# Reordering of the per-step work on the vector, scalar and tensor engines in the first edge phase (phase A), with a wait on the shared transpose bank adjusted

A Trainium2 kernel in raw Bass, reviewed for correctness before it was run.

## The reference

~~~python
import numpy as np
import jax
import jax.numpy as jnp
def _softmax(x, axis=-1):
    return jax.nn.softmax(x, axis=axis)
def _gelu(x):
    return jax.nn.gelu(x, approximate=True)
def _silu(x):
    return jax.nn.silu(x)
def _sigmoid(x):
    return jax.nn.sigmoid(x)
def _layernorm(x, axis=-1, eps=1e-05):
    m = jnp.mean(x, axis=axis, keepdims=True)
    v = jnp.var(x, axis=axis, keepdims=True)
    return (x - m) / jnp.sqrt(v + eps)
def _scatter_add(tgt, idx, src, axis=0):
    return tgt.at[idx].add(src)
def _segment_sum(src, seg, n):
    return jax.ops.segment_sum(src, seg, n)
kernel_name = 'mk_gnn_resnorm_d2_gnn_r64_44184e'
def setup_inputs(seed: int=0):
    np.random.seed(seed)
    _w = jnp.asarray
    def _rec_inputs():
        import jax
        import jax.numpy as jnp
        _gk = jax.random.key(seed)
        x = -0.000202 + 1 * jax.random.normal(jax.random.fold_in(_gk, 1), (100000, 128), jnp.float32)
        src = jax.random.randint(jax.random.fold_in(_gk, 2), (25000,), 0, 100000, jnp.int32)
        dst = jnp.minimum((100000 * jax.random.uniform(jax.random.fold_in(_gk, 3), (25000,)) ** 2.0).astype(jnp.int32), 99999)
        _o = jnp.argsort(dst, stable=True)
        src = src[_o]
        dst = dst[_o]
        return (x, src, dst)
    x, src, dst = _rec_inputs()
    def _L0_gnn_setup():
        import jax, jax.numpy as jnp
        import numpy as np
        N_NODES = 50000
        N_EDGES = 9375
        D_IN = 128
        D_OUT = 128
        key = jax.random.key(seed)
        k1, k2, k3, k4 = jax.random.split(key, 4)
        x = jax.random.normal(k1, (N_NODES, D_IN), dtype=jnp.float32)
        edge_index = jax.random.randint(k2, (2, N_EDGES), 0, N_NODES, dtype=jnp.int64)
        W1 = jax.random.normal(k3, (2 * D_IN, D_OUT), dtype=jnp.float32) * (1.0 / np.sqrt(2 * D_IN))
        b1 = jnp.zeros((D_OUT,), dtype=jnp.float32)
        W2 = jax.random.normal(k4, (D_OUT, D_OUT), dtype=jnp.float32) * (1.0 / np.sqrt(D_OUT))
        b2 = jnp.zeros((D_OUT,), dtype=jnp.float32)
        return {'x': x, 'edge_index': edge_index, 'W1': W1, 'b1': b1, 'W2': W2, 'b2': b2}
    _L0_gnn_all = _L0_gnn_setup()
    _L0_gnn_in = {k: v for k, v in _L0_gnn_all.items() if k in ('W1', 'b1', 'W2', 'b2')}
    del _L0_gnn_all
    def _L1_gnn_setup():
        import jax, jax.numpy as jnp
        import numpy as np
        N_NODES = 50000
        N_EDGES = 12500
        D_IN = 128
        D_OUT = 128
        key = jax.random.key(seed)
        ks = jax.random.split(key, 8)
        x = jax.random.normal(ks[0], (N_NODES, D_IN), dtype=jnp.float32)
        edge_index = jax.random.randint(ks[1], (2, N_EDGES), 0, N_NODES, dtype=jnp.int64)
        s = 1.0 / np.sqrt(D_IN)
        so = 1.0 / np.sqrt(D_OUT)
        W1 = jax.random.uniform(ks[2], (D_IN, D_OUT), jnp.float32, -s, s)
        b1 = jax.random.uniform(ks[3], (D_OUT,), jnp.float32, -s, s)
        W2 = jax.random.uniform(ks[4], (D_OUT, D_OUT), jnp.float32, -so, so)
        b2 = jax.random.uniform(ks[5], (D_OUT,), jnp.float32, -so, so)
        Wres = jax.random.uniform(ks[6], (D_IN, D_OUT), jnp.float32, -s, s)
        bres = jax.random.uniform(ks[7], (D_OUT,), jnp.float32, -s, s)
        return {'x': x, 'edge_index': edge_index, 'W1': W1, 'b1': b1, 'W2': W2, 'b2': b2, 'Wres': Wres, 'bres': bres}
    _L1_gnn_all = _L1_gnn_setup()
    _L1_gnn_in = {k: v for k, v in _L1_gnn_all.items() if k in ('W1', 'b1', 'W2', 'b2', 'Wres', 'bres')}
    del _L1_gnn_all
    return {'x': x, 'src': src, 'dst': dst, 'L0_gnn_W1': _L0_gnn_in['W1'], 'L0_gnn_b1': _L0_gnn_in['b1'], 'L0_gnn_W2': _L0_gnn_in['W2'], 'L0_gnn_b2': _L0_gnn_in['b2'], 'L1_gnn_W1': _L1_gnn_in['W1'], 'L1_gnn_b1': _L1_gnn_in['b1'], 'L1_gnn_W2': _L1_gnn_in['W2'], 'L1_gnn_b2': _L1_gnn_in['b2'], 'L1_gnn_Wres': _L1_gnn_in['Wres'], 'L1_gnn_bres': _L1_gnn_in['bres']}
def reference(x, src, dst, L0_gnn_W1, L0_gnn_b1, L0_gnn_W2, L0_gnn_b2, L1_gnn_W1, L1_gnn_b1, L1_gnn_W2, L1_gnn_b2, L1_gnn_Wres, L1_gnn_bres):
    import jax
    import jax.numpy as jnp
    def _L0_gnn_ref(x, edge_index, W1, b1, W2, b2):
        import jax, jax.numpy as jnp
        import numpy as np
        N_NODES = 50000
        N_EDGES = 9375
        D_IN = 128
        D_OUT = 128
        row, col = (edge_index[0], edge_index[1])
        x_col = x[col]
        feat = jnp.concatenate([x_col, x[row] - x_col], axis=-1)
        h = jax.nn.relu(feat @ W1 + b1)
        messages = h @ W2 + b2
        out = jax.ops.segment_max(messages, col, num_segments=x.shape[0])
        out = jnp.where(jnp.isneginf(out), jnp.zeros_like(out), out)
        return out
    def _L1_gnn_ref(x, edge_index, W1, b1, W2, b2, Wres, bres):
        import jax, jax.numpy as jnp
        import numpy as np
        N_NODES = 50000
        N_EDGES = 12500
        D_IN = 128
        D_OUT = 128
        src = edge_index[0]
        dst = edge_index[1]
        agg = jax.ops.segment_sum(x[src], dst, num_segments=x.shape[0])
        h = x + agg
        h = jnp.maximum(h @ W1 + b1, 0.0) @ W2 + b2
        res = x @ Wres + bres
        return res + h
    edge_index = jnp.stack([src, dst])
    x = _layernorm(x + _L0_gnn_ref(x, edge_index, L0_gnn_W1, L0_gnn_b1, L0_gnn_W2, L0_gnn_b2), axis=-1)
    x = _layernorm(x + _L1_gnn_ref(x, edge_index, L1_gnn_W1, L1_gnn_b1, L1_gnn_W2, L1_gnn_b2, L1_gnn_Wres, L1_gnn_bres), axis=-1)
    return x
_drawn_inputs = setup_inputs
def setup_inputs(seed=0):
    import zlib
    import numpy as np
    out = dict(_drawn_inputs(seed))
    spreads = {'L0_gnn_b1': (0.0, 0.32), 'L0_gnn_b2': (0.0, 0.1)}
    factors = {'L1_gnn_b1': 3.307}
    for name, (base, spread) in spreads.items():
        noise = np.random.default_rng([zlib.crc32(name.encode()), seed]).standard_normal(out[name].shape)
        drawn = base * np.exp(spread * noise) if base else spread * noise
        out[name] = jnp.asarray(drawn.astype(out[name].dtype))
    for name, factor in factors.items():
        out[name] = (out[name] * factor).astype(out[name].dtype)
    return out
~~~

## The kernel before

This version passed the check below.

Parts that the change does not touch are left out, as marked.

~~~python
from contextlib import ExitStack
import concourse.bass as bass
from concourse import mybir
FP32 = mybir.dt.float32
BF16 = mybir.dt.bfloat16
FP16 = mybir.dt.float16
I32 = mybir.dt.int32
ALU = mybir.AluOpType
ACT = mybir.ActivationFunctionType
AX = mybir.AxisListType
P = 128
EPS = 1e-5
TILES = 4
ROWS = TILES * P
SLOTS = 4
BIG = 1 << 21
LOWEST = -3.0e38
PART = 512
def gnn_program(nc, x, src, dst, e_w1, e_b1, e_w2, e_b2, w1, b1, w2, b2, wres, bres, out):
    N, D = x.shape
    E = src.shape[0]
    UNITS = -(-N // ROWS)
    BODIES = UNITS // SLOTS
    assert UNITS == BODIES * SLOTS and N % 32 == 0 and (UNITS * ROWS - N) % TILES == 0
    GROUPS = -(-E // ROWS)
    OF_PARITY = [len(range(q, GROUPS, 2)) for q in range(2)]
    ETILES = GROUPS * TILES
    FULL = E // P
    REST = E - FULL * P
    STEPS = GROUPS + 3
    HEAD = 8
    FIRST_A = HEAD + STEPS
    A_STEPS = 4
    A_UNITS = GROUPS // A_STEPS
    A_LAST = FIRST_A + A_UNITS
    BORDER = A_LAST + STEPS - GROUPS
    FIRST_B = BORDER + SLOTS
    FIRST_C = FIRST_B + STEPS
    SRC_FIRST = GROUPS
    LAST = BODIES - 1
    XD_SLOTS = 2 * SLOTS
    FLIGHT = 16
    EVEN = 16
    PART_ROWS = (FULL - P) // EVEN * EVEN
    EARLY = GROUPS // 2 + 1
    assert FIRST_C + SLOTS < UNITS and D == P and N <= PART * PART
    ctx = ExitStack()
    with ctx:
        def sb(name, shape, dt=FP32):
            return ctx.enter_context(nc.sbuf_tensor(name, shape, dt))
        def ps(name):
            return ctx.enter_context(nc.psum_tensor(name, [P, ROWS], FP32))
        def sem(name):
            return ctx.enter_context(nc.semaphore(name))
        def sems(name, n):
            return [sem(f"{name}{i}") for i in range(n)]
        x1e_table = nc.dram_tensor("x1e_table", [2 * GROUPS * ROWS, D], FP32, kind="Internal").ap()
        x1eT_spill = nc.dram_tensor("x1eT_spill", [P, GROUPS * ROWS], FP32, kind="Internal").ap()
        src_dram = nc.dram_tensor("src_dram", [ETILES, P], FP32, kind="Internal").ap()
        mask_dram = nc.dram_tensor("mask_dram", [2, ETILES, P], BF16, kind="Internal").ap()
# ... lines 61 to 81 left out
        WHOLE = E // ROWS
        assert WHOLE % SLOTS == 0
        WHOLE_TILES = FULL - WHOLE * TILES
        LATE = WHOLE - SLOTS
# ... lines 86 to 185 left out
        xt_done = sem("xt_done")
        x1eT_done = sem("x1eT_done")
        spilled = sems("spilled", 2)
        tabled = sems("tabled", 2)
# ... lines 190 to 200 left out
        SRC_IDX_STEP = 2
        WEIGHT_STEPS = SRC_IDX_STEP + 7
        SRC_STEP = WEIGHT_STEPS + 2
        SCAT_STEP = WEIGHT_STEPS + 4
        MASK_STEP = WEIGHT_STEPS + 6
        IDX_STEP = WEIGHT_STEPS + 7
        PARTS_STEP = IDX_STEP + 4
        SETUP_STEPS = PARTS_STEP + 1
        BODY_SHIFT = (SLOTS * ROWS).bit_length() - 1
        assert SLOTS * ROWS == 1 << BODY_SHIFT
        HALF = P * P
        A_ROWS, B_ROWS, Y_ROWS = slice(0, TILES), slice(TILES, 2 * TILES), slice(2 * TILES, 3 * TILES)
# ... lines 213 to 269 left out
        def _(sp):
# ... lines 271 to 339 left out
            def spill(g):
                if is_group(g):
                    wait(sp, x1eT_done, g + 1)
                    sp.dma_start(x1eT_spill[:, g * ROWS:(g + 1) * ROWS], x1eT[:, g % 2, :]).then_inc(spilled[g % 2], 16)
            def lead_a():
# ... lines 345 to 407 left out
        def _(pool):
# ... lines 409 to 423 left out
            SRC, DST, SCAT, PLACE = range(4)
# ... lines 425 to 486 left out
        def _(dve):
# ... lines 488 to 541 left out
            def compare(g):
                if is_group(g):
                    r = g % SLOTS
                    dve.wait_ge(src_loaded[r], 16 * (g // SLOTS + 1))
                    wait(dve, pos_done, g - SLOTS + 1)
                    v.tensor_scalar(steps[:, r, 0, :], src_bc[:, r, :], first[:, 0:1], None, ALU.is_ge)
                    v.tensor_scalar(steps[:, r, 1, :], src_bc[:, r, :], first[:, 1:2], None,
                                    ALU.is_ge).then_inc(steps_done, 1)
            def find(g):
                if is_group(g):
                    q = g % 2
                    dve.wait_ge(cand_done, g + 1)
                    wait(dve, pos_done, g - 1)
                    v.tensor_tensor(match[:, q, :], psE[q][:, :], src_bc[:, g % SLOTS, :],
                                    ALU.is_equal).then_inc(match_done, 1)
            def keep_places(g):
                if is_group(g):
                    dve.wait_ge(pos_done, g + 1)
                    v.tensor_copy(places[:, g * TILES:(g + 1) * TILES, :],
                                  psE[2 + g % 2][:, 0:2 * TILES]
                                  .rearrange("p (n c) -> p n c", c=2)).then_inc(places_done, 1)
            def lead_s():
                dve.wait_ge(s_above, 48)
                v.tensor_tensor(deltas[:, :, :, :].rearrange("p a h j -> p a (h j)"), parts, parts_above,
                                ALU.subtract).then_inc(s_deltas, 1)
            def step_s(s, n):
                compare(s)
                norm1_scale(n + 1)
                find(s - 2)
                norm1_var(n + 2)
                norm1_stats(n + 3)
                recip(n)
                keep_places(s - 3)
            def lead_a():
                dve.wait_ge(places_done, GROUPS)
                dve.wait_ge(s_own, 1)
                v.tensor_copy(own_row, idx[:, 3, 0:ETILES]).then_inc(s_place, 1)
                dve.wait_ge(s_place, 1)
                v.scalar_tensor_tensor(out=to_match, in0=places[:, :, 0], scalar=-float(P), in1=own_row, op0=ALU.add,
                                       op1=ALU.subtract).then_inc(s_place, 1)
                dve.wait_ge(s_place, 2)
                v.tensor_tensor(to_match, to_match, places[:, :, 1], ALU.mult).then_inc(s_place, 1)
                dve.wait_ge(s_place, 3)
                v.tensor_tensor(idx[:, 3, 0:ETILES], to_match, own_row, ALU.add).then_inc(s_place, 1)
                copy_xs(0)
            def copy_xs(g):
                if is_group(g):
                    dve.wait_ge(ts_done, g + 1)
                    wait(dve, eh_done, g - 1)
                    v.tensor_copy(xsT[:, g % 2, :], psE[0][:, :]).then_inc(xsT_done, 1)
            def xs_stats(g):
                if is_group(g):
                    for t in range(TILES):
                        await_landing(dve, src_number(g) + t)
                    stats(bn_x, group_rows(g), bnx_done)
            def xs_var(g):
                if is_group(g):
                    dve.wait_ge(bnx_done, g + 1)
                    for t in range(TILES):
                        last = v.bn_aggr(mv_e[:, (g + 1) % 2, TILES + t, :], bn_x[:, t, :])
                    last.then_inc(varx_done, 1)
            def both_recip(s):
                if is_joint(s):
                    part = joint(s)
                    dve.wait_ge(stde_done, s)
                    v.reciprocal(rs_e[:, s % 2, part], sd_e[:, s % 2, part]).then_inc(rstde_done, 1)
            def scale_z(s):
                g = s - 2
                if is_group(g):
                    q = g % 2
                    dve.wait_ge(rstde_done, s)
                    wait(dve, xt_done, g - 1)
                    wait(dve, tabled[q], 16 * (g // 2))
                    v.tensor_tensor(tiles(x1e_rows[:, q, :]), tiles(psE[3][:, :]),
                                    rs_e[:, s % 2, 0:TILES].unsqueeze(2).broadcast_to([P, TILES, P]),
                                    ALU.mult).then_inc(x1e_done, 1)
            def segment_max(g):
                if is_group(g):
                    q = g % 2
                    dve.wait_ge(mask_loaded[q], 16 * (g // 2 + 1))
                    dve.wait_ge(m_done, g + 1)
                    wait(dve, max_done, g)
                    v.tensor_tensor_scan(scanT[:, q, :], mask[:, q, :], psE[2][:, :],
                                         0.0 if g == 0 else scanT[:, 1 - q, ROWS - 1:ROWS],
                                         ALU.add, ALU.max).then_inc(max_done, 1)
            def residual0(g):
                if is_group(g):
                    q = g % 2
                    dve.wait_ge(max_done, g + 1)
                    dve.wait_ge(xdT_done, g + 1)
                    wait(dve, bt_done, g - 1)
                    v.scalar_tensor_tensor(out=zT[:, q, :], in0=scanT[:, q, :], scalar=bias_cols[:, 1:2],
                                           in1=xdT[:, q, :], op0=ALU.add, op1=ALU.add).then_inc(zT_done, 1)
            def step_a(s, n, h):
                both_recip(s)
                scale_z(s)
                segment_max(s - 1)
                residual0(s - 1)
                xs_stats(s)
                xs_var(s)
                copy_xs(s + 1)
                if n is not None:
                    if h == 0:
                        norm1_scale(n + 1)
                    if h == 1:
                        norm1_var(n + 2)
                    if h == 2:
                        norm1_stats(n + 3)
                    if h == A_STEPS - 1:
                        recip(n)
            def segment_sum(g):
                if is_group(g):
                    q = g % 2
                    dve.wait_ge(maskb_loaded[q], 16 * (g // 2 + 1))
                    dve.wait_ge(zt_done, g + 1)
                    wait(dve, sum_done, g)
                    v.tensor_tensor_scan(zsT_sum[:, q, :], mask[:, q, :], psE[0][:, :],
                                         0.0 if g == 0 else zsT_sum[:, 1 - q, ROWS - 1:ROWS],
                                         ALU.mult, ALU.add).then_inc(sum_done, 1)
            def add_dst(g):
                if is_group(g):
                    q = g % 2
                    dve.wait_ge(x1eT_loaded[q], 16 * (g // 2 + 1))
                    dve.wait_ge(sum_done, g + 1)
                    wait(dve, we_done, g - 1)
                    v.tensor_tensor(sumT[:, q, :], zsT_sum[:, q, :], x1eT[:, q, :], ALU.add).then_inc(hsum_done, 1)
            def lead_b():
                dve.wait_ge(eh_done, GROUPS)
            def step_b(s, n):
                norm1_scale(n + 1)
                norm1_var(n + 2)
                norm1_stats(n + 3)
                segment_sum(s)
                add_dst(s)
                recip(n, is_group(s - 2))
                finish(n - 3)
            v.memset(eps_col[:, :], EPS)
            v.memset(place_w[:, 1:2], 1.0)
            v.memset(place_w[:, 2:3], float(P))
            v.memset(place_w[:, 3:4], 0.0)
            v.memset(parts_above[0:1, :, 0:P], 0.0)
            dve.wait_ge(s_rown, 1)
            v.tensor_copy(place_w[:, 0:1], row_number[:, :])
            dve.wait_ge(s_is, 16 * 4)
            link(v.tensor_copy(idx_f[:, 0, :, :], idx_in[:, 0, :, :]))
            norm1_stats(0)
            norm1_var(0)
            dve.wait_ge(s_pe, 1)
            link(v.tensor_copy(idx[:, 0, :], psE[0][:, 0:2 * P]))
            assert step[0] == SRC_IDX_STEP
            norm1_stats(1)
            recip(-2)
            norm1_var(1)
            norm1_scale(0)
            recip(-1)
            dve.wait_ge(s_w, 16 * 11)
            dve.wait_ge(s_c, 1)
            v.tensor_tensor(wd[:, :], raw[:, W1A, :], raw[:, W1B, :], ALU.subtract)
            link(v.tensor_tensor(wtmp[:, 0, :], raw[:, RES, :], ident[:, :], ALU.add))
            norm1_scale(1)
            dve.wait_ge(s_pe, 2)
            v.tensor_copy(wc1[:, :], psE[2][:, 0:P])
            link(v.tensor_copy(wtmp[:, 1:3, :], psE[2][:, P:3 * P].rearrange("p (a b) -> p a b", a=2)))
            link(v.tensor_tensor(brow[:, 2, :], brow[:, 0, :], brow[:, 1, :], ALU.add))
            link(v.reduce_sum(bsum[:, 0:1], brow[:, 2, :], axis=AX.X))
            link(v.tensor_scalar(bsum[:, 1:2], bsum[:, 0:1], 1.0 / P, None, ALU.mult))
            link(v.tensor_scalar(brow[:, 2, :], brow[:, 2, :], bsum[:, 1:2], None, ALU.subtract))
            dve.wait_ge(s_pe, 3)
            v.tensor_copy(wc2[:, :], psE[3][:, P:2 * P])
            link(v.scalar_tensor_tensor(out=wcr[:, :], in0=brow[:, 2, :], scalar=1.0 / P, in1=psE[3][:, 0:P],
                                        op0=ALU.mult, op1=ALU.add))
            assert step[0] == WEIGHT_STEPS
            norm1_stats(2)
            def set_sources():
                dve.wait_ge(s_i, 16 * 18)
                link(v.tensor_copy(idx_f[:, 1:5, :, :], idx_in[:, 1:5, :, :]))
                v.tensor_scalar(first[:, :], idx_f[:, 2, :, 0], 1.0 / PART, 1.0, ALU.mult, ALU.add)
                link(v.tensor_scalar(src_value, idx_f[:, 0, :, :].rearrange("p h e -> p (h e)"), 1.0 / PART, 1.0,
                                     ALU.mult, ALU.add))
                assert step[0] == SRC_STEP
            def set_scatters():
                link(v.tensor_tensor(same[:, :, :], idx_f[:, 1, :, :], idx_f[:, 3, :, :], ALU.is_equal))
                link(v.scalar_tensor_tensor(out=idx_f[:, 2, :, :], in0=same[:, :, :], scalar=float(BIG),
                                            in1=idx_f[:, 2, :, :], op0=ALU.mult, op1=ALU.add))
                assert step[0] == SCAT_STEP
            def set_masks():
                link(v.tensor_tensor(same[:, :, :], idx_f[:, 1, :, :], idx_f[:, 4, :, :], ALU.is_equal))
                v.tensor_scalar(mask_rows[:, 0, :, :], same[:, :, :], 1.0, -LOWEST, ALU.subtract, ALU.mult)
                link(v.tensor_copy(mask_rows[:, 1, :, :], same[:, :, :]))
                assert step[0] == MASK_STEP
            def set_indices():
                dve.wait_ge(s_pe, 4)
                v.tensor_copy(idx[:, 1, :], psE[1][:, 0:2 * P])
                link(v.tensor_copy(idx[:, 2, :], psE[1][:, 2 * P:4 * P]))
                assert step[0] == IDX_STEP
# ... lines 737 to 766 left out
        def _(act):
# ... lines 768 to 776 left out
                    act.wait_ge(w1_done, n + 1)
                    wait(act, y_done, n - 1)
                    a.activation(hT[:, n % 2, :], psH[:, :], ACT.Relu, bias=bias_cols[:, 2:3]).then_inc(hT_done, 1)
            def copy_xT(n):
                if is_unit(n):
                    act.wait_ge(t_done, n + 1)
                    wait(act, y_done, n - 3)
                    a.activation(xT[:, n % SLOTS, :], psT[:, :], ACT.Copy, bias=1.0).then_inc(xT_done, 1)
            def squares(unused, rows, var, done):
                for t in range(TILES):
                    last = a.activation(unused[:, cut(t)], rows[:, cut(t)], ACT.Square, scale=P ** -0.5,
                                        accum_out=var[:, t, 1:2])
                last.then_inc(done, 1)
            def norm2_var(n):
                if is_unit(n):
                    act.wait_ge(y_done, n + 1)
                    squares(junk[:, 0, :], psY[n % 2], mv[:, (n + 3) % SLOTS, B_ROWS, :], var2_done)
            def root(n, y=False):
                part = roots_of(n, y)
                if is_unit(n + 2):
                    act.wait_ge(var1_done, n + 3)
                if is_unit(n - 3):
                    act.wait_ge(var2_done, n - 2)
                a.activation(sd[:, n % SLOTS, part], mv[:, n % SLOTS, part, 1], ACT.Sqrt,
                             bias=eps_col[:, 0:1]).then_inc(std_done, 1)
            def finish(n):
                if is_unit(n):
                    slot = (n + 3) % SLOTS
                    act.wait_ge(rstd_done, n + 6)
                    wait(act, stored[n % SLOTS], 16 * (n // SLOTS))
                    for t in range(TILES):
                        last = a.activation(o_rows[:, n % SLOTS, cut(t)], psY[n % 2][:, cut(t)], ACT.Copy,
                                            scale=rs[:, slot, TILES + t:TILES + t + 1])
                    last.then_inc(o_done, 1)
            def dense(n):
                norm2_var(n - 3)
                relu(n - 1)
                root(n)
                copy_xT(n)
                if n < FIRST_B:
                    finish(n - 3)
            def head(n):
                if n == 0:
                    copy_xT(0)
                    root(0)
                else:
                    dense(n)
            def nothing():
                pass
            def step_s(s, n):
                dense(n)
            def copy_xd(g):
                if is_group(g):
                    act.wait_ge(tx_done, g + 1)
                    wait(act, eh_done, g - 1)
                    wait(act, zT_done, g - 1)
                    a.copy(xdT[:, g % 2, :], psE[1][:, :]).then_inc(xdT_done, 1)
            def z_var(g):
                if is_group(g):
                    act.wait_ge(bt_done, g + 1)
                    squares(junk[:, 1, :], psE[3], mv_e[:, g % 2, 0:TILES, :], varz_done)
            def relu0(g):
                if is_group(g):
                    act.wait_ge(eh_done, g + 1)
                    wait(act, m_done, g - 1)
                    a.activation(ehT[:, g % 2, :], psE[0][:, :], ACT.Relu, bias=bias_cols[:, 0:1]).then_inc(ehT_done, 1)
            def both_roots(s):
                if is_joint(s):
                    part = joint(s)
                    if part.start == 0:
                        act.wait_ge(varz_done, s - 1)
                    if part.stop > TILES:
                        act.wait_ge(varx_done, s)
                    a.activation(sd_e[:, s % 2, part], mv_e[:, s % 2, part, 1], ACT.Sqrt,
                                 bias=eps_col[:, 0:1]).then_inc(stde_done, 1)
            def scale_xs(s):
                g = s - 1
                if is_group(g):
                    act.wait_ge(rstde_done, s)
                    act.wait_ge(tx_done, g + 1)
                    for t in range(TILES):
                        rows = edge_rows[:, cut(g * TILES + t)]
                        last = a.activation(rows, rows, ACT.Copy,
                                            scale=rs_e[:, s % 2, TILES + t:TILES + t + 1])
                    last.then_inc(scaled_done, 1)
            def copy_x1eT(g):
                if is_group(g):
                    q = g % 2
                    act.wait_ge(xt_done, g + 1)
                    wait(act, spilled[q], 16 * (g // 2))
                    a.activation(x1eT[:, q, :], psE[1][:, :], ACT.Copy, bias=1.0).then_inc(x1eT_done, 1)
            def lead_a():
                copy_xd(0)
            def step_a(s, n, h):
                scale_xs(s)
                relu0(s)
                copy_x1eT(s - 2)
                z_var(s - 1)
                both_roots(s + 1)
                copy_xd(s + 1)
                if n is not None:
                    if h == 0:
                        relu(n - 1)
                    if h == 1:
                        copy_xT(n)
                    if h == 2:
                        norm2_var(n - 3)
                        root(n)
                    if h == A_STEPS - 1:
                        finish(n - 3)
            def relu1(g):
                if is_group(g):
                    act.wait_ge(we_done, g + 1)
                    wait(act, ye_done, g - 1)
                    a.activation(eh2T[:, g % 2, :], psE[1][:, :], ACT.Relu, bias=bias_cols[:, 2:3]).then_inc(eh2_done, 1)
            def y_var(g, n):
                if is_group(g):
                    act.wait_ge(ye_done, g + 1)
                    squares(junk[:, 1, :], psE[2 + g % 2], mv[:, n % SLOTS, Y_ROWS, :], vary_done)
            def y_ready(g):
                if is_group(g):
                    act.wait_ge(vary_done, g + 1)
            def finish1(g, n):
                if is_group(g):
                    act.wait_ge(rstd_done, n + 3)
                    for t in range(TILES):
                        at = 2 * TILES + t
                        last = a.activation(edge_rows[:, cut(g * TILES + t)], psE[2 + g % 2][:, cut(t)],
                                            ACT.Copy, scale=rs[:, n % SLOTS, at:at + 1])
                    last.then_inc(res_done, 1)
            def step_b(s, n):
                finish1(s - 3, n - 1)
                norm2_var(n - 3)
                relu(n - 1)
                relu1(s - 1)
                y_var(s - 2, n)
                copy_xT(n)
                y_ready(s - 2)
                root(n, is_group(s - 2))
            root(-2)
            root(-1)
            act.wait_ge(s_w, 16 * 11)
            walk(head, dense, nothing, step_s, lead_a, step_a, nothing, step_b)
        @block.tensor
        def _(pe):
            t_ = nc.tensor
            def transpose4(to, rows, done=None, number=None):
                for t in range(TILES):
                    if number is not None:
                        await_landing(pe, number + t)
                    last = t_.transpose(to[:, cut(t)], rows[:, cut(t)], ident[:, :])
                if done is not None:
                    last.then_inc(done, 1)
            def product_tiles(to, h, xt, which):
                for t in which:
                    t_.matmul(to[:, cut(t)], h[:, cut(t)], wc2[:, :], start=t == 0, stop=False, skip_group_check=True)
                    last = t_.matmul(to[:, cut(t)], xt[:, cut(t)], wcr[:, :], start=False, stop=t == TILES - 1,
                                     skip_group_check=True)
                return last
            def product_rows(to, h, xt, done):
                product_tiles(to, h, xt, range(TILES)).then_inc(done, 1)
            def first_product(n):
                if is_unit(n):
                    pe.wait_ge(xT_done, n + 1)
                    wait(pe, hT_done, n)
                    t_.matmul(psH[:, :], wc1[:, :], xT[:, n % SLOTS, :], start=True, stop=True).then_inc(w1_done, 1)
            def transposed(n):
                if is_unit(n):
                    pe.wait_ge(x1_done, n + 1)
                    wait(pe, xT_done, n)
                    transpose4(psT, x1[:, n % 2, :], t_done)
            def second_product(n):
                if is_unit(n):
                    pe.wait_ge(hT_done, n + 1)
                    wait(pe, o_done, n - 1)
                    product_rows(psY[n % 2], hT[:, n % 2, :], xT[:, n % SLOTS, :], y_done)
            def second_half(n, half):
                if half == 0:
                    pe.wait_ge(hT_done, n + 1)
                    wait(pe, o_done, n - 1)
                    product_tiles(psY[n % 2], hT[:, n % 2, :], xT[:, n % SLOTS, :], range(TILES // 2))
                else:
                    product_tiles(psY[n % 2], hT[:, n % 2, :], xT[:, n % SLOTS, :],
                                  range(TILES // 2, TILES)).then_inc(y_done, 1)
            def first_half(n):
                first_product(n - 1)
                transposed(n)
            def dense(n):
                first_half(n)
                second_product(n - 2)
            def transpose_indices():
                pe.wait_ge(s_dv, SCAT_STEP)
                for n in range(2):
                    for h in range(2):
                        last = t_.transpose(psE[1][:, cut(2 * n + h)], idx_f[:, 1 + n, h, :], ident[:, :])
                last.then_inc(s_pe, 1)
            def head(n):
                if n > 0:
                    first_half(n)
                if n == 2:
                    pe.wait_ge(s_dv, WEIGHT_STEPS)
                second_product(n - 2)
                if n == 2:
                    transpose_indices()
            def lead_s():
                pe.wait_ge(s_dv, IDX_STEP)
                pe.wait_ge(s_deltas, 1)
            def candidates(g):
                if is_group(g):
                    q = g % 2
                    pe.wait_ge(steps_done, g + 1)
                    wait(pe, match_done, g - 1)
                    for a in range(2):
                        for h in range(2):
                            last = t_.matmul(psE[q][:, :], deltas[:, a, h, :], steps[:, g % SLOTS, h, :],
                                             start=a + h == 0, stop=a + h == 2)
                    last.then_inc(cand_done, 1)
            def place(g):
                if is_group(g):
                    q, r = g % 2, g % SLOTS
                    pe.wait_ge(match_done, g + 1)
                    wait(pe, places_done, g - 1)
                    for t in range(TILES):
                        to = psE[2 + q][:, 2 * t:2 * t + 2]
                        t_.matmul(to, match[:, q, cut(t)], place_w[:, 0:2], start=True, stop=False,
                                  skip_group_check=True)
                        t_.matmul(to, steps[:, r, 0, cut(t)], place_w[:, 2:4], start=False, stop=False,
                                  skip_group_check=True)
                        last = t_.matmul(to, steps[:, r, 1, cut(t)], place_w[:, 2:4], start=False, stop=True,
                                         skip_group_check=True)
                    last.then_inc(pos_done, 1)
            def step_s(s, n):
                candidates(s - 1)
                first_half(n)
                second_product(n - 2)
                place(s - 2)
            def transpose_in(g):
                if is_group(g):
                    wait(pe, ehT_done, g)
                    transpose4(psE[0], group_rows(g), ts_done, src_number(g))
                    wait(pe, xdT_done, g)
                    wait(pe, x1eT_done, g - 2)
                    transpose4(psE[1], xd_rows(g), tx_done, dst_number(g))
            def lead_a():
                pe.wait_ge(match_done, GROUPS)
                pe.wait_ge(places_done, GROUPS)
                transpose_in(0)
            def edge_product1(g):
                if is_group(g):
                    q = g % 2
                    pe.wait_ge(xsT_done, g + 1)
                    t_.matmul(psE[0][:, :], raw[:, W1B, :], xsT[:, q, :], start=True, stop=False)
                    pe.wait_ge(xdT_done, g + 1)
                    t_.matmul(psE[0][:, :], wd[:, :], xdT[:, q, :], start=False, stop=True).then_inc(eh_done, 1)
            def edge_product2(g):
                if is_group(g):
                    pe.wait_ge(ehT_done, g + 1)
                    wait(pe, max_done, g)
                    t_.matmul(psE[2][:, :], raw[:, EW2, :], ehT[:, g % 2, :], start=True, stop=True).then_inc(m_done, 1)
            def center_z(g):
                if is_group(g):
                    q = g % 2
                    pe.wait_ge(zT_done, g + 1)
                    wait(pe, x1e_done, g)
                    for t in range(TILES):
                        last = t_.matmul(psE[3][:, cut(t)], zT[:, q, cut(t)], center[:, :], start=t == 0,
                                         stop=t == TILES - 1, skip_group_check=True)
                    last.then_inc(bt_done, 1)
            def transpose_x1e(g):
                if is_group(g):
                    pe.wait_ge(x1e_done, g + 1)
                    pe.wait_ge(xdT_done, min(g + 3, GROUPS))
                    wait(pe, x1eT_done, g)
                    transpose4(psE[1], x1e_rows[:, g % 2, :], xt_done)
            def step_a(s, n, h):
                edge_product2(s - 1)
                edge_product1(s)
                if n is not None:
                    if h == 0:
                        first_product(n - 1)
                    if h == 1:
                        transposed(n)
                    if h >= 2:
                        second_half(n - 2, h - 2)
                transpose_x1e(s - 2)
                center_z(s - 1)
                transpose_in(s + 1)
            def transpose_src(g):
                if is_group(g):
                    wait(pe, sum_done, g)
                    transpose4(psE[0], group_rows(g), zt_done, z_number(g))
            def edge_product3(g):
                if is_group(g):
                    q = g % 2
                    pe.wait_ge(hsum_done, g + 1)
                    wait(pe, eh2_done, g)
                    t_.matmul(psE[1][:, :], wc1[:, :], sumT[:, q, :], start=True, stop=True).then_inc(we_done, 1)
            def edge_product4(g):
                if is_group(g):
                    q = g % 2
                    pe.wait_ge(eh2_done, g + 1)
                    wait(pe, res_done, g - 1)
                    product_rows(psE[2 + q], eh2T[:, q, :], x1eT[:, q, :], ye_done)
            def lead_b():
                pe.wait_ge(x1eT_done, GROUPS)
                pe.wait_ge(max_done, GROUPS)
            def step_b(s, n):
                first_half(n)
                edge_product3(s - 1)
                transpose_src(s)
                second_product(n - 2)
                edge_product4(s - 1)
            pe.wait_ge(s_c, 1)
            pe.wait_ge(s_dv, 1)
            for h in range(2):
                last = t_.transpose(psE[0][:, cut(h)], idx_f[:, 0, h, :], ident[:, :])
            last.then_inc(s_pe, 1)
            transposed(0)
            pe.wait_ge(s_w, 16 * 11)
            pe.wait_ge(s_dv, SRC_IDX_STEP + 1)
            t_.matmul(psE[2][:, 0:P], center[:, :], raw[:, W1R, :], start=True, stop=True)
            t_.matmul(psE[2][:, P:2 * P], wtmp[:, 0, :], center[:, :], start=True, stop=True)
            t_.transpose(psE[2][:, 2 * P:3 * P], raw[:, W2R, :], ident[:, :]).then_inc(s_pe, 1)
            pe.wait_ge(s_dv, SRC_IDX_STEP + 2)
            t_.matmul(psE[3][:, 0:P], wtmp[:, 1, :], center[:, :], start=True, stop=True)
            t_.matmul(psE[3][:, P:2 * P], wtmp[:, 2, :], center[:, :], start=True, stop=True).then_inc(s_pe, 1)
            walk(head, dense, lead_s, step_s, lead_a, step_a, lead_b, step_b)
_INS = ["x", "src", "dst", "L0_gnn_W1", "L0_gnn_b1", "L0_gnn_W2", "L0_gnn_b2", "L1_gnn_W1", "L1_gnn_b1",
        "L1_gnn_W2", "L1_gnn_b2", "L1_gnn_Wres", "L1_gnn_bres"]
def kernel(**inputs):
    import numpy as np
    import concourse.bacc as bacc
    from concourse.bass_utils import run_bass_kernel_spmd
    nc = bacc.Bacc("TRN2", target_bir_lowering=False, num_devices=1)
    arrays, args = {}, []
    for name in _INS:
        a = np.ascontiguousarray(inputs[name])
        arrays[f"in_{name}"] = a
        args.append(nc.dram_tensor(f"in_{name}", a.shape, mybir.dt.from_np(a.dtype), kind="ExternalInput").ap())
    shape = inputs["x"].shape
    args.append(nc.dram_tensor("out_0", shape, FP32, kind="ExternalOutput").ap())
    gnn_program(nc, *args)
    r = run_bass_kernel_spmd(nc, [arrays], core_ids=[0])
    return r.results[0]["out_0"]
~~~

## The change

The change shortens the critical chain of each phase A step. The vector engine runs the segment maximum and residual first, the scalar engine runs the ReLU and the copy of the transposed destination rows early, and the tensor engine transposes the next group's inputs before it centres and transposes the finished group. Because `transpose_in(s + 1)` now precedes `transpose_x1e(s - 2)` in a step, its wait on `x1eT_done` is relaxed from `g - 2` to `g - 3`. The values computed are meant to stay the same.

~~~diff
--- before.py
+++ after.py
@@ -632,15 +632,15 @@
                     wait(dve, bt_done, g - 1)
                     v.scalar_tensor_tensor(out=zT[:, q, :], in0=scanT[:, q, :], scalar=bias_cols[:, 1:2],
                                            in1=xdT[:, q, :], op0=ALU.add, op1=ALU.add).then_inc(zT_done, 1)
             def step_a(s, n, h):
+                segment_max(s - 1)
+                residual0(s - 1)
                 both_recip(s)
                 scale_z(s)
-                segment_max(s - 1)
-                residual0(s - 1)
+                copy_xs(s + 1)
                 xs_stats(s)
                 xs_var(s)
-                copy_xs(s + 1)
                 if n is not None:
                     if h == 0:
                         norm1_scale(n + 1)
                     if h == 1:
@@ -867,14 +867,14 @@
                     a.activation(x1eT[:, q, :], psE[1][:, :], ACT.Copy, bias=1.0).then_inc(x1eT_done, 1)
             def lead_a():
                 copy_xd(0)
             def step_a(s, n, h):
+                relu0(s)
                 scale_xs(s)
-                relu0(s)
-                copy_x1eT(s - 2)
+                copy_xd(s + 1)
                 z_var(s - 1)
                 both_roots(s + 1)
-                copy_xd(s + 1)
+                copy_x1eT(s - 2)
                 if n is not None:
                     if h == 0:
                         relu(n - 1)
                     if h == 1:
@@ -1014,9 +1014,9 @@
                 if is_group(g):
                     wait(pe, ehT_done, g)
                     transpose4(psE[0], group_rows(g), ts_done, src_number(g))
                     wait(pe, xdT_done, g)
-                    wait(pe, x1eT_done, g - 2)
+                    wait(pe, x1eT_done, g - 3)
                     transpose4(psE[1], xd_rows(g), tx_done, dst_number(g))
             def lead_a():
                 pe.wait_ge(match_done, GROUPS)
                 pe.wait_ge(places_done, GROUPS)
@@ -1057,11 +1057,11 @@
                     if h == 1:
                         transposed(n)
                     if h >= 2:
                         second_half(n - 2, h - 2)
+                transpose_in(s + 1)
+                center_z(s - 1)
                 transpose_x1e(s - 2)
-                center_z(s - 1)
-                transpose_in(s + 1)
             def transpose_src(g):
                 if is_group(g):
                     wait(pe, sum_done, g)
                     transpose4(psE[0], group_rows(g), zt_done, z_number(g))
~~~

## The check

The check is the build for the chip, then a run in the instruction-level simulator with its race detector on. The run must end, and the outputs must be finite and agree with the reference within bounds. The ways it can end:

A. it passes
B. a data race: two accesses to the same memory (SBUF, PSUM or DRAM) that nothing orders, a PSUM bank conflict among them
C. a semaphore race: a wait that different increments can meet, or an increment or clear that is not ordered with a wait and can change what the wait sees
D. deadlock or hang: instructions wait on each other for ever, whether the build finds the cycle, the simulator stops, or the run times out
E. NaN or inf turns up in an output or on the way
F. wrong values: finite, but they differ from the reference by more than the check allows
G. a read of memory that was never written or still holds another tile's data, or an access out of bounds
H. the build refuses the kernel: no space, an operand or instruction that the hardware rules do not allow, or a check of the builder such as low-precision accumulation
I. the chip stops the program with an error

## The review, before the run

Sizes: E = 25000 gives GROUPS = 49. Each `psE[i]` is [128, 512] fp32, one full 2 KiB bank. A count of c on `xdT_done`, `x1eT_done` or `x1e_done` covers groups 0 to c-1.

**psE[1], the doubtful place.** Two producers share this bank in phase A. `transpose_in(g)` writes the destination rows, which ACT reads in `copy_xd(g)`. `transpose_x1e(g)` writes the normalised rows, which ACT reads in `copy_x1eT(g)`.

Old PE order in step s: `transpose_x1e(s - 2)`, then `transpose_in(s + 1)`.
- The first had to follow `copy_xd(s)`. With g = s-2, `pe.wait_ge(xdT_done, min(g + 3, GROUPS))` asks for s+1, which is exactly that.
- The second had to follow `copy_x1eT(s - 2)`, and the wait `g - 2` asked for s-1, again exact.

New PE order: `transpose_in(s + 1)`, `center_z(s - 1)`, `transpose_x1e(s - 2)`.
- `transpose_in(s + 1)` must follow `copy_x1eT(s - 3)`. `wait(pe, x1eT_done, g - 3)` asks for s-2, which is right.
- `transpose_x1e(s - 2)` must now follow `copy_xd(s + 1)`, so it needs `xdT_done` >= s+2, or g+4. The line still says g+3, which covers copies 0 to s only.

Concretely, at s = 2 PE writes the destination rows of group 3 into psE[1]. It then needs only `xdT_done` >= 3 (groups 0 to 2) and `x1e_done` >= 1 before it writes group 0's rows over them. `copy_xd(3)` may still be waiting or reading.

Other paths that could supply the order:
- `x1e_done` >= s-1 comes from `scale_z(s)`. It follows `stde_done` >= s, set by `both_roots(s)` in ACT step s-1, before `copy_xd(s + 1)` in ACT step s.
- `center_z(s - 1)` waits for `zT_done` >= s and `x1e_done` >= s-1. `residual0(s - 1)` needs only `xdT_done` >= s.
- `x1eT_done` >= s-2 comes from ACT step s-1.
- `tabled` and `xt_done` inside `scale_z` concern older groups.

None follows `copy_xd(s + 1)`. `tx_done` orders write before read, but nothing orders that read before the next write. The pair is exposed for g = 0 to 45; later groups are saved by the cap at GROUPS. By the Trainium skill's PSUM page, a TensorE write and a ScalarE read in the same bank and quadrant also collide, without arbitration.

**Deadlock.** No cycle found.
- PE `transpose_in(s + 1)` needs `relu0(s)`, now first in ACT's step; that needs `edge_product1(s)`, earlier on PE.
- ACT `copy_xd(s + 1)` needs `residual0(s - 1)`, which needs `edge_product2(s - 1)`, first on PE.
- `both_recip(s)` needs `both_roots(s)` from the previous ACT step.
- `copy_xs(s + 1)` needs `transpose_in(s + 1)`, which does not wait for `scale_z(s)`.

**psE[0].** `transpose_in` waits for `ehT_done` >= g, and `edge_product1` waits for `xsT_done` and `xdT_done`. Safe.

**psE[2].** `m_done` against `max_done` is unchanged. Safe.

**psE[3].** `center_z(s - 1)` waits for `x1e_done` >= s-1, so `scale_z(s)` has read the bank, and `z_var(s - 2)` precedes that through `stde_done`. Safe.

**xdT, zT, x1e_rows.** `copy_xd(s + 1)` waits for `zT_done` >= s and `eh_done` >= s before reusing its half; `residual0` waits for `bt_done`; `scale_z` waits for `xt_done` and `tabled`. Safe.

**mv_e, sd_e, rs_e.** `xs_var(s)` still follows `both_recip(s)`, and `both_roots(s + 1)` still follows `varz_done` and `varx_done`. Safe.

**edge_rows.** `scale_xs(s)` still waits for `rstde_done` >= s and `tx_done` >= s. Safe.

**Counts, shapes, numerics.** Each helper still runs as often as before, with the same increments. No operand, dtype or shape changes.

Least trust: `pe.wait_ge(xdT_done, min(g + 3, GROUPS))` in `transpose_x1e`, which matches the old order. Wrong values could follow if the overwrite wins, but the race detector should report the unordered pair first.

A 0.05, B 0.86, C 0.02, D 0.02, E 0.01, F 0.03, G 0.01, H 0.00, I 0.00
Forecast: B

## The result

The version failed with a data race.

~~~text
PsumBankConflict: PSUM bank conflict (core 0): Activation READ(psE1) and the earlier PE WRITE(psE1) both use PSUM bank 5, partitions 0-31, and nothing orders them: the earlier instruction is PE instruction #1619 and engine Activation is only synchronized with PE instructions through #1611. Two engines may not access one 2048-byte PSUM bank within the same 32-partition quadrant at the same time, reads included and whether or not their bytes overlap (here partitions 0-127 on PE and 0-127 on Activation): the bank is one single-ported RAM per partition and the hardware does not arbitrate. On trn2 the NEFF runs to completion and NRT reports TRAINIUM_NC_ERROR_TYPE_PSUM_COLLISION (NRT_EXEC_COMPLETED_WITH_ERR, code 1004), a colliding read can return corrupted data and a colliding Activation or DVE write is mostly dropped; measured for every pairing of a PE write, an Activation read or write and a DVE read or write in one block, clean across quadrants and across banks. Order the two with a semaphore wait, or put them on different banks. (neuron-cc's scheduler fences such pairs, in a pass concourse does not run; Tile serializes the accesses to each PSUM bank.)
Prior Instruction I-18267 :  PE Matmult out=[dt.float32@psE1_set+384:[[512, 128], [1, 128]]] in=[dt.float32@ident_set:[[128, 128], [1, 128]], dt.float32@shared_set+2432:[[3072, 128], [1, 128]]] start_tensor_calc=True stop_tensor_calc=True is_transpose=True tile_size=(128, 128) tile_position=(0, 0)  update:S[xt_done]++1
Current Instruction I-12189 : ACT TensorCopy wait:S[zT_done]>=2 out=[dt.float32@xdT_set+512:[[1024, 128], [1, 512]]] in=[dt.float32@psE1_set:[[512, 128], [1, 512]]]  update:S[xdT_done]++1
~~~

## The repair

A later version passed the same check. Against the failing version:

~~~diff
--- before.py
+++ after.py
@@ -1039,19 +1039,19 @@
                     pe.wait_ge(zT_done, g + 1)
                     wait(pe, x1e_done, g)
                     for t in range(TILES):
                         last = t_.matmul(psE[3][:, cut(t)], zT[:, q, cut(t)], center[:, :], start=t == 0,
                                          stop=t == TILES - 1, skip_group_check=True)
                     last.then_inc(bt_done, 1)
             def transpose_x1e(g):
                 if is_group(g):
                     pe.wait_ge(x1e_done, g + 1)
-                    pe.wait_ge(xdT_done, min(g + 3, GROUPS))
+                    pe.wait_ge(xdT_done, min(g + 4, GROUPS))
                     wait(pe, x1eT_done, g)
                     transpose4(psE[1], x1e_rows[:, g % 2, :], xt_done)
             def step_a(s, n, h):
                 edge_product2(s - 1)
                 edge_product1(s)
                 if n is not None:
                     if h == 0:
                         first_product(n - 1)
                     if h == 1:
~~~

## Why

**The fault.** `psE[1]` is one PSUM bank that carries two kinds of data in phase A. `transpose_in(g)` writes destination rows, which ACT reads in `copy_xd(g)`. `transpose_x1e(g)` writes normalised rows, which ACT reads in `copy_x1eT(g)`. Each write must wait until the previous contents have been read, so the right count depends on the order of the two producers on PE.

The old step ran `transpose_x1e(s - 2)` before `transpose_in(s + 1)`. The contents before `transpose_x1e(s - 2)` were the rows of group s. With g = s - 2, the line `pe.wait_ge(xdT_done, min(g + 3, GROUPS))` asks for s + 1 copies, which is exact.

The change swapped the producers. The contents before `transpose_x1e(s - 2)` are now the rows of group s + 1, so s + 2 copies are needed, which is g + 4. The change adapted the wait in `transpose_in` from g - 2 to g - 3, which is exact for the new order. The wait in `transpose_x1e` kept the old count.

**The reported pair.** The ACT instruction waits for `S[zT_done]>=2`. In `copy_xd` that wait is `wait(act, zT_done, g - 1)`, so g = 3; the output offset `xdT_set+512` fits `g % 2` = 1. This is `copy_xd(s + 1)` at s = 2. PE's write carries `update:S[xt_done]` and lands at `psE1_set+384`, so it is the last of the four transposes of `transpose_x1e`. At s = 2 that is `transpose_x1e(0)`.

`copy_xd(3)` waits for `tx_done` of 4, which orders it after the last transpose of `transpose_in(3)`. Between that and the reported write PE issues four matmuls of `center_z(1)` and four transposes of `transpose_x1e(0)`. Eight instructions is the gap between #1611 and #1619, if separate waits are not numbered.

`transpose_x1e(0)` needed only `x1e_done` of 1 and `xdT_done` of 3, which covers `copy_xd(0)` to `copy_xd(2)`. Both sides also wait, among other things, for one event, `rstde_done` reaching 2. On DVE it releases `scale_z(2)`, whose `x1e_done` releases PE. On ACT it releases `scale_xs(2)`, and `copy_xd(3)` comes after that in code order. Nothing joins the two branches, and the tool lists the PE write as the earlier one.

The same gap exists for g = 0 to 45. From g = 46 the cap at 49 makes both counts equal.

**The repair.** It changes one line: `pe.wait_ge(xdT_done, min(g + 4, GROUPS))`. For g = 0 PE now waits for four copies, so `copy_xd(3)` has read the bank before `transpose_x1e(0)` writes it. This is a cure and not a silencing, because it restores the read-before-overwrite order for every group.

It does not close a cycle. `copy_xd(s + 1)` waits for `transpose_in(s + 1)`, `edge_product1(s - 1)` and `residual0(s - 1)`, and in ACT's order it follows `scale_xs(s)` and `relu0(s)`, which waits for `edge_product1(s)`. PE's part of these, with `edge_product2(s - 1)` for the residual, is earlier in PE's order than `transpose_x1e(s - 2)`.

Every reordering on DVE, ACT and PE stays in the passing version, and so does g - 3 in `transpose_in`. Those lines are therefore not at fault by themselves; the swap on PE only made the unchanged count too small.

**Not settled.** The run stopped at the conflict, so it does not show what the output would have been.

## On a chip

Yes, it can do harm, depending on timing: both instructions use all 128 partitions of the same bank, and by the Trainium skill's PSUM page an overlap of a TensorE write and a ScalarE read raises a collision error with status 1004 and mostly gives the reader wrong data. By the code, even without overlap in time, `copy_xd` would read normalised rows in place of destination rows if PE wrote first. No chip run is shown.

## The review in hindsight

The review was right, in the letter and in the place. The deciding step was to recompute both waits on `psE[1]` for the new producer order and not only the one that the diff touched: "`transpose_x1e(s - 2)` must now follow `copy_xd(s + 1)`, so it needs `xdT_done` >= s+2, or g+4. The line still says g+3". Its worked case, s = 2 with group 3's rows overwritten by group 0's, is the pair that the tool reported.

It also looked for an indirect order through `x1e_done`, `zT_done` and `x1eT_done`. It found that `both_roots(s)` on ACT lies one step before `copy_xd(s + 1)`, which ruled out a hidden guarantee through `x1e_done`. Its range of exposed groups, 0 to 45, agrees with the arithmetic of the cap. The repair's g + 4 is the count that the review named.

## What to carry to other kernels

When two producers that share one PSUM bank change places in an engine's order, recompute the wait of both, since each must follow the read of whatever now precedes it. A diff that adapts one of the two waits calls for a look at the other, which may not appear in the diff. Write out one trip with real group numbers and compare the count that the wait asks for with the count that the last reader gives. A wait on data being ready does not by itself show that the previous contents of the bank have been read.
